# A change to a kernel

A Trainium2 kernel in raw Bass. Each change is traced through the code before it is run; then its result is given, and at the end why.

## The inputs

From the reference program:

~~~python
kernel_name = 'mk_adaln_d1_jaxref_r8_61d2ea'
~~~

The reference program's inputs, by name, type and shape:

~~~text
L0_attn_x: float32 [4, 512, 128]
L0_attn_Wd_q_w: float32 [128, 64]
L0_attn_Wd_q_b: float32 [64]
L0_attn_Wu_q_w: float32 [64, 128]
L0_attn_Wu_q_b: float32 [128]
L0_attn_Wq_r_w: float32 [64, 128]
L0_attn_Wq_r_b: float32 [128]
L0_attn_Wk_r_w: float32 [128, 128]
L0_attn_Wk_r_b: float32 [128]
L0_attn_Wd_kv_w: float32 [128, 64]
L0_attn_Wd_kv_b: float32 [64]
L0_attn_Wu_k_w: float32 [64, 128]
L0_attn_Wu_k_b: float32 [128]
L0_attn_Wu_v_w: float32 [64, 128]
L0_attn_Wu_v_b: float32 [128]
L0_attn_Wo_w: float32 [128, 128]
L0_attn_Wo_b: float32 [128]
L0_ffn_Wg: float32 [128, 8]
L0_ffn_W1: float32 [8, 128, 512]
L0_ffn_b1: float32 [8, 512]
L0_ffn_W2: float32 [8, 512, 128]
L0_ffn_b2: float32 [8, 128]
L0_c: float32 [4, 128]
L0_wmod: float32 [128, 768]
~~~

## The kernel

This version passes the check below. Parts that the changes do not touch are left out, as marked.

~~~python
import numpy as np
import concourse.bass as bass
from concourse import mybir
from contextlib import ExitStack
NB, L, D = 4, 512, 128
NT = NB * L
NH, HD = 16, 8
DC = 64
TC = L // 128
NS = NB * NH // 4
NE, FF, CAP = 8, 512, 2
TOP = NT * CAP // NE
FC = FF // 128
SC = TOP // 128
SCALE = 1.0 / 12.0
EPS = 1e-5
PART_Q = [0, 0, 0, 1, 1, 2]
PART_K = [1, 0, 2, 0, 1, 0]
PR = 8 * len(PART_Q)
HW = D + NE + D
ROUNDS = 15
CHUNKS, SLOT_BANK = ((0, 2), (2, NE)), (2, 6)
M_GA, M_SB, M_CB, M_GB = range(4)
def build(nc, t, out):
    fp32, bf16, fp16, i32 = mybir.dt.float32, mybir.dt.bfloat16, mybir.dt.float16, mybir.dt.int32
    ACT = mybir.ActivationFunctionType
    ALU = mybir.AluOpType
    AX = mybir.AxisListType
    ds = bass.ds
    qs_dram = nc.dram_tensor("q_parts", [NB, len(PART_Q), 2, HD, 8, L], bf16, kind="Internal").ap()
    ks_dram = nc.dram_tensor("k_parts", [NB, len(PART_Q), 2, HD, 8, L], bf16, kind="Internal").ap()
    rows_dram = nc.dram_tensor("rows", [NT, HW], fp32, kind="Internal").ap()
    ctx = ExitStack()
    with ctx:
        def sb(name, shape, dt=fp32):
            return ctx.enter_context(nc.sbuf_tensor(name, shape, dt))
        def sem(name):
            return ctx.enter_context(nc.semaphore(name))
        X = sb("X", [128, NB * TC, D])
# ... lines 40 to 63 left out
        MQ, EK = (sb(n, [128, 2, 2, L], bf16) for n in ("MQ", "EK"))
        MK, EQ = (sb(n, [128, 2, 2, 2, L], bf16) for n in ("MK", "EQ"))
# ... lines 66 to 69 left out
        PT = big[:, :].rearrange("p (u j c q) -> p u j c q", u=2, j=4, c=TC)
        VA = sb("VA", [128, 2, TC, 4, 32])
# ... lines 72 to 74 left out
        def carve():
            at = [0]
            def view(*shape, dt=fp32):
                n = int(np.prod(shape)) * (4 if dt in (fp32, i32) else 2) // 4
                v = big[:, at[0]:at[0] + n]
                at[0] += n
                assert at[0] <= 2 * 4 * TC * L
                v = v if dt == fp32 else v.bitcast(dt)
                names = "abcd"[:len(shape)]
                return v.rearrange(f"p ({' '.join(names)}) -> p {' '.join(names)}", **dict(zip(names, shape)))
            return view
        view = carve()
# ... lines 87 to 91 left out
        def flat(buf, letters):
            axes = " ".join(letters)
            return buf[:].rearrange(f"p {axes} -> p ({axes})")
# ... lines 95 to 99 left out
        rw = sb("rw", [128, NB * TC, D + NE])
# ... lines 101 to 103 left out
        ge = sb("ge", [128, NB * TC * NE])
        stat2, mv2 = sb("stat2", [128, NB * TC, 6]), sb("mv2", [128, NB * TC, 2])
        var2, rstd2 = sb("var2", [128, NB * TC]), sb("rstd2", [128, NB * TC])
        view = carve()
        NSEG = 128 // NE
        sv, junk, gt, eq, ep, sel, pp = (view(128) for _ in range(7))
        cnt3, cnt_gt = (view(4, dt=fp16)[:, 0:w] for w in (3, 1))
        reach3, ge3 = view(3), view(3, 128)
        reached, lim, lim1 = (view(1) for _ in range(3))
        cand3, base, found = view(3, dt=i32), view(1, dt=i32), view(1, dt=i32)
        posi, posa, posb = (view(128, dt=i32) for _ in range(3))
        posa_h, posb_h = view(128, dt=fp16), view(128, dt=fp16)
        one_a, one_b = view(128, 16, dt=fp16), view(128, 32, dt=fp16)
        slots = view(NE * 32)
        assert NSEG * 128 == NT
        ex = sb("ex", [128, 2, SC, HW])
        w1s, w2s = sb("w1s", [D, 2, FF]), sb("w2s", [128, 2, FC, D])
        view = carve()
        exT, hid, yb, gg, ys = view(2, TOP), view(2, FC, TOP), view(2, SC, D), view(2, SC, D), view(2, SC, D)
        idx = sb("idx", [128, NE, SC], i32)
        b1c, b2r = sb("b1c", [128, NE, FC]), sb("b2r", [128, NE, D])
        same_e, lower = sb("same_e", [128, 128], fp16), sb("lower", [128, 128])
        scale_t, cand_t = sb("scale_t", [128, ROUNDS]), sb("cand_t", [128, ROUNDS + 1, 3], i32)
        iota32, tok16 = sb("iota32", [128, 32], fp16), sb("tok16", [128, NSEG], fp16)
        ones = sb("ones", [128, 128])
        ps = ctx.enter_context(nc.psum_tensor("ps", [128, 8, 512], fp32))
        l_x = [sem(f"l_x{b}") for b in range(NB)]
        l_id, l_w, l_tab, l_c = sem("l_id"), sem("l_w"), sem("l_tab"), sem("l_c")
        s_silu, s_mod, s_modc, s_modr = sem("s_silu"), sem("s_mod"), sem("s_modc"), sem("s_modr")
        s_stat, s_ln = sem("s_stat"), sem("s_ln")
        s_const = sem("s_const")
        s_rstd, s_xn = sem("s_rstd"), sem("s_xn")
        s_T, s_hT, s_CT, s_ct, s_V, s_vd = (sem(n) for n in ("s_T", "s_hT", "s_CT", "s_ct", "s_V", "s_vd"))
        s_held = sem("s_held")
# ... lines 138 to 153 left out
        s_st2, s_v2, s_r2, s_xn2, s_xm2, s_h2 = (
            sem(n) for n in ("s_st2", "s_v2", "s_r2", "s_xn2", "s_xm2", "s_h2"))
        s_h2t, s_h2e, s_lg, s_gl, s_ge, s_g1, s_g = (
            sem(n) for n in ("s_h2t", "s_h2e", "s_lg", "s_gl", "s_ge", "s_g1", "s_g"))
        w_out, w_row = sem("w_out"), sem("w_row")
        w_gb = sem("w_gb")
        l_top = sem("l_top")
        s_cnt, s_tot, s_cand, s_sig, s_sel, s_selp, s_tk = (
            sem(n) for n in ("s_cnt", "s_tot", "s_cand", "s_sig", "s_sel", "s_selp", "s_tk"))
        s_one_ab, s_slot, s_idx, s_ones = sem("s_one_ab"), sem("s_slot"), sem("s_idx"), sem("s_ones")
        l_w1 = [sem(f"l_w1_{u}") for u in range(2)]
        l_w2 = [sem(f"l_w2_{u}") for u in range(2)]
        g_in = [sem(f"g_in{u}") for u in range(2)]
        w_sc = [sem(f"w_sc{u}") for u in range(2)]
        s_gt, s_gx, s_gg, s_up, s_gelu, s_dn, s_yb, s_yo = (
            sem(n) for n in ("s_gt", "s_gx", "s_gg", "s_up", "s_gelu", "s_dn", "s_yb", "s_yo"))
        block = ctx.enter_context(nc.Block())
        @block.sync
        def _(sp):
# ... lines 173 to 182 left out
            sp.dma_start(sin_t[:], t["sin"]).then_inc(l_tab, 16)
            sp.dma_start(bv_row[:], t["brow"][0:1, :].to_broadcast([128, D])).then_inc(l_tab, 16)
            sp.dma_start(bo_row[:], t["brow"][1:2, :].to_broadcast([128, D])).then_inc(l_tab, 16)
            sp.dma_start(wo[:], t["wo"]).then_inc(l_tab, 16)
            sp.dma_start(wg[:], t["wg"]).then_inc(l_tab, 16)
            for dst, src in ((b1c, "b1c"), (same_e, "same_e"), (lower, "lower"), (scale_t, "scale_t"), (cand_t, "cand_t"),
                             (iota32, "iota32"), (tok16, "tok16")):
                sp.dma_start(dst[:], t[src]).then_inc(l_top, 16)
            sp.dma_start(b2r[:], t["b2"].unsqueeze(0).to_broadcast([128, NE, D])).then_inc(l_top, 16)
            def store_parts(b, u):
                for buf, dram, order, done, w in ((kp, ks_dram, PART_K, s_kl, w_k),
                                                  (qp, qs_dram, PART_Q, s_ql, w_q)):
                    sp.wait_ge(done, b + 1)
                    places = dram[b].rearrange("j a d h t -> (a d h) j t")
                    for p in range(3):
                        at = [j for j in range(len(order)) if order[j] == p]
                        step = at[1] - at[0] if len(at) > 1 else 1
                        sp.dma_start(
                            places[:, at[0]:at[-1] + 1:step, :],
                            buf[:, u, p, :].unsqueeze(1).to_broadcast([128, len(at), L])).then_inc(w[u], 16)
            def load_group(s, kbuf, qbuf, slot, done):
                for buf, part in ((kbuf, ks_dram), (qbuf, qs_dram)):
                    for half in range(2):
                        if isinstance(s, int):
                            src = part[s // 4:s // 4 + 1, :, half, :, 2 * (s % 4):2 * (s % 4) + 2, :]
                        else:
                            src = part[ds(s // 4, 1), :, half, :, ds((s % 4) * 2, 2), :]
                        rows = slice(64 * half, 64 * half + PR)
                        sp.dma_start(buf[rows, slot, half] if buf in (MK, EQ) else buf[rows, slot],
                                     src.rearrange("o j d i t -> (o j) d (i t)")).then_inc(done, 16)
            def load_max(s, slot):
                sp.wait_ge(s_parts, s + 1)
                for half in range(2):
                    for p in range(3):
                        r = 64 * half + PR + p
                        sp.dma_start(EQ[r:r + 1, slot, half].rearrange("p i q -> p (i q)"),
                                     mxp[8 * half:8 * half + 8, slot, p, :]).then_inc(l_e[slot], 16)
            def step(s, u, more_max=True, more=True):
                if more_max:
                    sp.wait_ge(s_mx, 8 * (s + 2))
                    load_group(s + 3, MK, MQ, 1 - u, l_m[1 - u])
                if more:
                    if not (isinstance(s, int) and s == 0):
                        sp.wait_ge(s_sc, 16 * s)
                    load_group(s + 1, EK, EQ, 1 - u, l_e[1 - u])
                    load_max(s + 1, 1 - u)
# ... lines 229 to 252 left out
            sp.wait_ge(s_gate, 2)
            for b in range(NB):
                sp.dma_start(
                    rows_dram[b * L:(b + 1) * L, D + NE:HW].rearrange("(c p) d -> p c d", p=128),
                    modrow[:, b:b + 1, M_GB * D:(M_GB + 1) * D].to_broadcast([128, TC, D])).then_inc(w_gb, 16)
            for b in range(NB):
                sp.wait_ge(s_x2, b + 1)
                sp.dma_start(out[b].rearrange("(c p) d -> p c d", p=128),
                             x2[:, b * TC:(b + 1) * TC, :]).then_inc(w_out, 16)
            sp.wait_ge(s_g, NB)
            sp.dma_start(rows_dram[:, 0:D + NE].rearrange("(n p) d -> p n d", p=128), rw[:]).then_inc(w_row, 16)
            def load_expert(e, u):
                if isinstance(e, int):
                    a, b = t["w1"][e], t["w2"][e]
                else:
                    a = t["w1"][ds(e, 1)].rearrange("o h f -> (o h) f")
                    b = t["w2"][ds(e, 1)].rearrange("o f h -> (o f) h")
                    sp.wait_ge(s_up, (e - 1) * FC)
                sp.dma_start(w1s[:, u, :], a).then_inc(l_w1[u], 16)
                if not isinstance(e, int):
                    sp.wait_ge(s_dn, e - 1)
                sp.dma_start(w2s[:, u, :, :], b.rearrange("(c p) h -> p c h", p=128)).then_inc(l_w2[u], 16)
# ... lines 275 to 280 left out
        def _(pool):
            for s_ in (s_kt, s_qt, s_kf, s_u, s_qad, s_qf):
                pool.sem_inc(s_, 1)
            for s_ in (*w_k, *w_q):
                pool.sem_inc(s_, 16)
            nc.gpsimd.memset(mhalf[:], -0.5).then_inc(s_const, 1)
            pool.wait_ge(s_const, 1)
            for b in range(NB):
                t4 = slice(b * TC, (b + 1) * TC)
                pool.wait_ge(s_ln, b + 1)
                nc.gpsimd.tensor_tensor(rstd[:, t4], var[:, t4], mhalf[:, t4], ALU.pow).then_inc(s_rstd, 1)
            nc.gpsimd.memset(EK[:], 1.0).then_inc(s_one, 1)
            for buf in (MQ, MK, EQ):
                nc.gpsimd.memset(buf[:], 0.0).then_inc(s_one, 1)
            nc.gpsimd.memset(VA[:], 0.0).then_inc(s_prep, 1)
            pool.wait_ge(s_prep, 1)
            nc.gpsimd.memset(VA[:, :, :, :, HD:HD + 1], 1.0).then_inc(s_prep, 1)
            nc.gpsimd.memset(ones[:], 1.0).then_inc(s_ones, 1)
            nc.gpsimd.memset(wg_wide[:], 0.0).then_inc(s_prep, 1)
            pool.wait_ge(s_prep, 3)
            pool.wait_ge(l_tab, 96)
            nc.gpsimd.tensor_copy(wg_wide[:, 15:143].rearrange("p (e s) -> p e s", e=NE)[:, :, 0:1],
                                  wg[:].unsqueeze(2)).then_inc(s_prep, 1)
            with pool.Fori(0, NB // 2) as it:
                for u in range(2):
                    b = it * 2 + u
                    pool.wait_ge(s_qt, b + 2)
                    nc.gpsimd.tensor_tensor(qad[:], qcs[:], qss[:], ALU.add).then_inc(s_qad, 1)
                    pool.wait_ge(s_qad, b + 2)
                    pool.wait_ge(s_u, b + 2)
                    nc.gpsimd.tensor_tensor(qf[:], qad[:], qu[:], ALU.add).then_inc(s_qf, 1)
                    pool.wait_ge(s_qf, b + 2)
                    pool.wait_ge(s_qh, b + 1)
                    nc.gpsimd.tensor_tensor(qr[:], qf[:], qp[:, u, 0, :], ALU.subtract).then_inc(s_qr, 1)
                    pool.wait_ge(s_qm, b + 1)
                    nc.gpsimd.tensor_tensor(qp[:, u, 2, :], qr[:], qp[:, u, 1, :], ALU.subtract).then_inc(s_ql, 1)
            pool.wait_ge(s_prep, 2)
            def values(s, u):
                if not (isinstance(s, int) and s < 2):
                    pool.wait_ge(s_pv, s - 1)
                pool.sem_inc(s_held, 1)
                src = (Vall[:, s // 4, s % 4] if isinstance(s, int)
                       else Vall[:, ds(s // 4, 1), ds(s % 4, 1)].rearrange("p a b c d -> p (a b c) d"))
                nc.gpsimd.tensor_copy(VA[:, u, :, :, 0:HD],
                                      src.rearrange("p c (j d) -> p c j d", d=HD)).then_inc(s_va, 1)
            def max_parts(s, u):
# ... lines 327 to 329 left out
                pool.sem_inc(s_held, 1)
                nc.gpsimd.tensor_copy(mxp[:, u, 0, :], mxn[:]).then_inc(s_pp, 1)
                pool.wait_ge(s_pp, 3 * s + 1)
                nc.gpsimd.tensor_tensor(mxr[:], mxn[:], mxp[:, u, 0, :], ALU.subtract).then_inc(s_pp, 1)
                pool.wait_ge(s_pp, 3 * s + 2)
                pool.sem_inc(s_held, 1)
                nc.gpsimd.tensor_copy(mxp[:, u, 1, :], mxr[:]).then_inc(s_pp, 1)
                pool.wait_ge(s_pp, 3 * s + 3)
                nc.gpsimd.tensor_tensor(mxp[:, u, 2, :], mxr[:], mxp[:, u, 1, :],
# ... lines 339 to 346 left out
            nc.gpsimd.tensor_tensor(xv, xv, bo_g[:].unsqueeze(2).to_broadcast([128, NB, TC, D]),
                                    ALU.add).then_inc(s_xb, 1)
            with pool.Fori(1, NS // 2 - 1) as it:
                values(it * 2, 0)
# ... lines 351 to 355 left out
            def rstd_2(b):
                t4 = slice(b * TC, (b + 1) * TC)
                pool.wait_ge(s_v2, b + 1)
                nc.gpsimd.tensor_tensor(rstd2[:, t4], var2[:, t4], mhalf[:, 0:TC], ALU.pow).then_inc(s_r2, 1)
            def shift_2(b):
                pool.wait_ge(s_xm2, b + 1)
                nc.gpsimd.tensor_tensor(rw[:, b * TC:(b + 1) * TC, 0:D], xn2[:, b % 2],
                                        modrow[:, b:b + 1, M_SB * D:(M_SB + 1) * D].to_broadcast([128, TC, D]),
                                        ALU.add).then_inc(s_h2, 1)
            rstd_2(0)
            rstd_2(1)
            shift_2(0)
            rstd_2(2)
            values(15, 1)
            shift_2(1)
            shift_2(2)
            rstd_2(3)
            out_rows = out.rearrange("b l d -> (b l) d")
            def gather(e):
                if e >= 2:
                    pool.wait_ge(s_gg, e - 1)
                for c in range(SC):
                    pool.indirect_dma_start(
                        out=ex[:, e % 2, c, :], out_offset=None, in_=rows_dram,
                        in_offset=bass.IndirectOffsetOnAxis(ap=idx[:, e, c:c + 1], axis=0)).then_inc(g_in[e % 2], 16)
            def scatter(e):
                pool.wait_ge(s_yo, e + 1)
                if e > 0:
                    pool.wait_ge(w_sc[(e - 1) % 2], (e - 1) // 2 * 64 + 64)
                for c in range(SC):
                    pool.indirect_dma_start(
                        out=out_rows, out_offset=bass.IndirectOffsetOnAxis(ap=idx[:, e, c:c + 1], axis=0),
                        in_=ys[:, e % 2, c, :], in_offset=None, compute_op=ALU.add).then_inc(w_sc[e % 2], 16)
            pool.wait_ge(w_gb, 16 * NB)
            pool.wait_ge(w_row, 16)
# ... lines 391 to 401 left out
        def _(act):
            act.wait_ge(l_c, 32)
            nc.scalar.activation(se[:, 0, :], cT[:], ACT.Exp, scale=-1.0).then_inc(s_silu, 1)
            def modrow_out(b):
                act.wait_ge(s_mod, b + 2)
                nc.scalar.activation(modrow[:, b, :], ps[:, 2 + b % 2, :], ACT.Copy).then_inc(s_modr, 1)
# ... lines 408 to 410 left out
            def h_out(b):
                act.wait_ge(s_T, b + 1)
                nc.scalar.activation(hT[:, b, :], ps[:, 6 + b % 2, :], ACT.Identity,
                                     bias=modcol[:, 0, b:b + 1], scale=modcol[:, 1, b:b + 1]).then_inc(s_hT, 1)
            def ct_out(b):
                act.wait_ge(s_CT, b + 1)
                nc.scalar.activation(ct[:, b, :], ps[:, b % 2, :], ACT.Identity, bias=bcol[:, 0:1]).then_inc(s_ct, 1)
# ... lines 418 to 441 left out
            def max_out(s):
                act.wait_ge(s_mt, s + 1)
                if not (isinstance(s, int) and s == 0):
                    act.wait_ge(s_parts, s)
                nc.scalar.activation(mxn[:], ps[0:16, 7, 0:128], ACT.Copy).then_inc(s_mn, 1)
            def out_copy(s):
                act.wait_ge(s_pv, s + 1)
                if not (isinstance(s, int) and s == 0):
                    act.wait_ge(s_ot, s)
                nc.scalar.activation(osb[:], ps[:, 6, :], ACT.Copy).then_inc(s_oe, 1)
            def gates_out(b):
                act.wait_ge(s_gl, b + 1)
                cols = slice(b * TC * NE, (b + 1) * TC * NE)
                nc.scalar.activation(ge[:, cols], ps[:, 1, cols], ACT.Exp, scale=-1.0).then_inc(s_ge, 1)
            def step(s, u, prev=True, more_max=True, last=False):
                for n in range(16):
# ... lines 458 to 490 left out
            def gelu(e, u):
                if not (isinstance(e, int) and e < 2):
                    act.wait_ge(s_dn, e - 1)
                for f in range(FC):
                    act.wait_ge(s_up, e * FC + f + 1)
                    bias = b1c[:, e, f:f + 1] if isinstance(e, int) else b1c[:, ds(e, 1), f]
                    nc.scalar.activation(hid[:, u, f, :], ps[:, 1 + f, :], ACT.Gelu, bias=bias).then_inc(s_gelu, 1)
# ... lines 498 to 503 left out
        def _(dve):
# ... lines 505 to 510 left out
            def moments(b):
                t4 = slice(b * TC, (b + 1) * TC)
                dve.wait_ge(l_x[b], 16)
                for n in range(b * TC, (b + 1) * TC):
                    ins = nc.vector.bn_stats(stat[:, n, :], X[:, n, :])
                ins.then_inc(s_stat, 1)
                dve.wait_ge(s_stat, 2 * b + 1)
                for n in range(b * TC, (b + 1) * TC):
                    ins = nc.vector.bn_aggr(mv[:, n, :], stat[:, n, :])
                ins.then_inc(s_stat, 1)
                dve.wait_ge(s_stat, 2 * b + 2)
                nc.vector.tensor_scalar_add(var[:, t4], mv[:, t4, 1], EPS).then_inc(s_ln, 1)
            def norm(b):
                dve.wait_ge(s_rstd, b + 1)
                for n in range(b * TC, (b + 1) * TC):
                    ins = nc.vector.tensor_scalar(xn[:, n, :], X[:, n, :], mv[:, n, 0:1], rstd[:, n:n + 1],
                                                  ALU.subtract, ALU.mult)
                ins.then_inc(s_xn, 1)
# ... lines 529 to 555 left out
            def values_out(b):
                dve.wait_ge(s_V, b + 1)
                nc.vector.tensor_tensor(
                    Vall[:, b], ps[:, 4 + b % 2, :].rearrange("p (c g d) -> p g c d", c=TC, g=4),
                    bv_row[:].rearrange("p (g d) -> p g d", g=4).unsqueeze(2).to_broadcast([128, 4, TC, 32]),
                    ALU.add).then_inc(s_vd, 1)
# ... lines 562 to 567 left out
            with dve.Fori(0, NB // 2) as it:
                for u in range(2):
# ... lines 570 to 573 left out
                    nc.vector.scalar_tensor_tensor(out=kss[:], in0=ps[:, 3, :], scalar=bcol[:, 6:7], in1=sin_t[:],
                                                   op0=ALU.add, op1=ALU.mult).then_inc(s_kt, 1)
                    dve.wait_ge(s_kt, b + 2)
                    nc.vector.tensor_tensor(kad[:], kcs[:], kss[:], ALU.add).then_inc(s_kad, 1)
                    dve.wait_ge(s_kad, b + 1)
                    dve.wait_ge(s_kc, b + 1)
                    nc.vector.scalar_tensor_tensor(out=kf[:], in0=ps[:, 5, :], scalar=bcol[:, 4:5], in1=kad[:],
                                                   op0=ALU.add, op1=ALU.add).then_inc(s_kf, 1)
                    dve.wait_ge(s_qAB, b + 1)
                    dve.wait_ge(s_qad, b + 1)
                    nc.vector.scalar_tensor_tensor(out=qcs[:], in0=ps[:, 6, :], scalar=bcol[:, 2:3], in1=cos_t[:],
                                                   op0=ALU.add, op1=ALU.mult)
                    nc.vector.scalar_tensor_tensor(out=qss[:], in0=ps[:, 7, :], scalar=bcol[:, 3:4], in1=sin_t[:],
                                                   op0=ALU.add, op1=ALU.mult).then_inc(s_qt, 1)
                    dve.wait_ge(s_kh, b + 1)
                    nc.vector.tensor_tensor(kr[:], kf[:], kp[:, u, 0, :], ALU.subtract).then_inc(s_kr, 1)
                    dve.wait_ge(s_km, b + 1)
                    nc.vector.tensor_tensor(kp[:, u, 2, :], kr[:], kp[:, u, 1, :], ALU.subtract).then_inc(s_kl, 1)
            def normed(s):
                dve.wait_ge(s_ot, s + 1)
                o = ps[:, 7, :].rearrange("p (a d) -> p a d", d=32)
                nc.vector.reciprocal(rs[:].unsqueeze(2), o[:, :, HD:HD + 1]).then_inc(s_rs, 1)
                dve.wait_ge(s_rs, s + 1)
                dst = (An[:, s // 4, :, s % 4, :] if isinstance(s, int) else
                       An[:, ds(s // 4, 1), :, ds(s % 4, 1), :].rearrange("p a q g c -> p (a q g) c"))
                nc.vector.tensor_tensor(
                    dst.rearrange("p q (j d) -> p q j d", d=HD),
                    o.rearrange("p (q j) d -> p q j d", j=4)[:, :, :, 0:HD],
                    rs[:].rearrange("p (q j) -> p q j", j=4).unsqueeze(3).to_broadcast([128, TC, 4, HD]),
                    ALU.mult).then_inc(s_no, 1)
            def maxima(s, u, n):
                if n == 0 and not (isinstance(s, int) and s < 2):
                    dve.wait_ge(s_mt, s - 1)
                dve.wait_ge(s_mx, 8 * s + n + 1)
                nc.vector.tensor_reduce(mx[:, u, :].rearrange("p (h a) -> p h a", h=2)[:, :, n],
                                        ps[:, 2 * (n % 2):2 * (n % 2) + 2, :], AX.X, ALU.max,
                                        negate=True).then_inc(s_mxd, 1)
            def step(s, u, prev=True, more_max=True):
                for n in range(8):
                    if more_max:
                        maxima(s + 2, u, n)
                    if n == 5 and prev:
                        normed(s - 2)
            def residual(b):
                t4 = range(b * TC, (b + 1) * TC)
                rows = slice(b * TC, (b + 1) * TC)
                dve.wait_ge(s_y, b + 1)
                nc.vector.tensor_tensor(x2[:, rows], ps[:, 1, :].rearrange("p (c d) -> p c d", c=TC),
                                        X[:, rows, :], ALU.add).then_inc(s_x2, 1)
                dve.wait_ge(s_x2, b + 1)
                for n in t4:
                    ins = nc.vector.bn_stats(stat2[:, n, :], x2[:, n, :])
                ins.then_inc(s_st2, 1)
                dve.wait_ge(s_st2, b * 2 + 1)
                for n in t4:
                    ins = nc.vector.bn_aggr(mv2[:, n, :], stat2[:, n, :])
                ins.then_inc(s_st2, 1)
                dve.wait_ge(s_st2, b * 2 + 2)
                nc.vector.tensor_scalar_add(var2[:, rows], mv2[:, rows, 1], EPS).then_inc(s_v2, 1)
            def normed_2(b):
                dve.wait_ge(s_r2, b + 1)
                if b >= 2:
                    dve.wait_ge(s_h2, b - 1)
                for c in range(TC):
                    n = b * TC + c
                    ins = nc.vector.tensor_scalar(xn2[:, b % 2, c, :], x2[:, n, :], mv2[:, n, 0:1], rstd2[:, n:n + 1],
                                                  ALU.subtract, ALU.mult)
                ins.then_inc(s_xn2, 1)
                dve.wait_ge(s_xn2, b + 1)
                nc.vector.tensor_tensor(xn2[:, b % 2], xn2[:, b % 2],
                                        modrow[:, b:b + 1, M_CB * D:(M_CB + 1) * D].to_broadcast([128, TC, D]),
                                        ALU.mult).then_inc(s_xm2, 1)
                if b == NB - 1:
                    dve.wait_ge(s_xm2, b + 1)
                    dve.wait_ge(s_h2, b)
                    nc.vector.tensor_tensor(rw[:, b * TC:(b + 1) * TC, 0:D], xn2[:, b % 2],
                                            modrow[:, b:b + 1, M_SB * D:(M_SB + 1) * D].to_broadcast([128, TC, D]),
                                            ALU.add).then_inc(s_h2, 1)
            def a_out(b):
                dve.wait_ge(s_aT, b + 1)
                if b >= 2:
                    dve.wait_ge(s_y, b - 1)
                nc.vector.tensor_copy(aT[:, b % 2, :], ps[:, 0, :]).then_inc(s_aTe, 1)
            def h2_out(b):
                dve.wait_ge(s_h2t, b + 1)
                if b >= 2:
                    dve.wait_ge(s_gl, b - 1)
                nc.vector.tensor_copy(h2T[:, b % 2, :], ps[:, 2, :]).then_inc(s_h2e, 1)
            def gates_in(b):
                cols = slice(b * TC * NE, (b + 1) * TC * NE)
                dve.wait_ge(s_ge, b + 1)
                nc.vector.tensor_scalar_add(ge[:, cols], ge[:, cols], 1.0).then_inc(s_g1, 1)
                dve.wait_ge(s_g1, b + 1)
                nc.vector.reciprocal(rw[:, b * TC:(b + 1) * TC, D:D + NE],
                                     ge[:, cols].rearrange("p (n e) -> p n e", e=NE)).then_inc(s_g, 1)
            for n in range(8):
                maxima(0, 0, n)
            for n in range(8):
                maxima(1, 1, n)
            step(0, 0, prev=False)
            step(1, 1, prev=False)
            with dve.Fori(1, NS // 2 - 1) as it:
                step(it * 2, 0)
                step(it * 2 + 1, 1)
# ... lines 678 to 683 left out
            normed_2(0)
            normed(12)
            residual(2)
            normed_2(1)
            h2_out(0)
            normed_2(2)
            h2_out(1)
            normed(13)
            normed(14)
            gates_in(0)
            h2_out(2)
            gates_in(1)
            normed(15)
            a_out(3)
            residual(3)
            normed_2(3)
            gates_in(2)
            h2_out(3)
            dve.wait_ge(s_sig, 1)
            nc.vector.tensor_scalar_add(junk, sv, 1.0).then_inc(s_sig, 1)
            dve.wait_ge(l_top, 16 * 8)
            dve.wait_ge(s_sig, 2)
            nc.vector.reciprocal(sv, junk)
            nc.vector.memset(base, 0)
            nc.vector.tensor_copy(cand3, cand_t[:, 0, :]).then_inc(s_sig, 1)
            gates_in(3)
            dve.wait_ge(s_sig, 3)
            with dve.Fori(0, ROUNDS // 5) as it:
                for v in range(5):
                    k = it * 5 + v
                    for j in range(3):
                        ins = nc.vector.tensor_scalar(ge3[:, j, :], sv, cand3[:, j:j + 1].bitcast(fp32), None, ALU.is_ge,
                                                      ALU.add, accum_out=cnt3[:, j:j + 1])
                    ins.then_inc(s_cnt, 1)
                    dve.wait_ge(s_tot, k + 1)
                    nc.vector.tensor_scalar(reach3, ps[:, 0, 0:3], float(TOP), None, ALU.is_ge, ALU.add,
                                            accum_out=reached).then_inc(s_cand, 1)
                    dve.wait_ge(s_cand, k * 3 + 1)
                    nc.vector.tensor_scalar(found, reached, scale_t[:, ds(k, 1)], None, ALU.mult).then_inc(s_cand, 1)
                    dve.wait_ge(s_cand, k * 3 + 2)
                    nc.vector.scalar_tensor_tensor(
                        out=cand3, in0=cand_t[:, ds(k + 1, 1), :].rearrange("p o j -> p (o j)"), scalar=base,
                        in1=found.to_broadcast([128, 3]), op0=ALU.bitwise_xor, op1=ALU.bitwise_xor)
                    nc.vector.tensor_tensor(base, base, found, ALU.bitwise_xor).then_inc(s_cand, 1)
                    dve.wait_ge(s_cand, k * 3 + 3)
            step_ = [0]
            def link(ins):
                step_[0] += 1
                ins.then_inc(s_tk, 1)
                dve.wait_ge(s_tk, step_[0])
            link(nc.vector.tensor_scalar(gt, sv, base.bitcast(fp32), None, ALU.is_gt, ALU.add, accum_out=cnt_gt))
            link(nc.vector.tensor_scalar(eq, sv, base.bitcast(fp32), None, ALU.is_equal))
            dve.wait_ge(s_ones, 1)
            nc.vector.tensor_tensor_scan(ep, ones[:], eq, 0.0, ALU.mult, ALU.add).then_inc(s_sel, 1)
            dve.wait_ge(s_selp, 1)
            link(nc.vector.tensor_scalar(lim1, ps[:, 0, 0:1], -1.0, float(TOP), ALU.mult, ALU.add))
            link(nc.vector.tensor_tensor(lim, lim1, ps[:, 0, 1:2], ALU.subtract))
            link(nc.vector.scalar_tensor_tensor(out=junk, in0=ep, scalar=lim, in1=eq, op0=ALU.is_le, op1=ALU.mult))
            link(nc.vector.tensor_tensor(sel, junk, gt, ALU.add))
            nc.vector.tensor_tensor_scan(pp, ones[:], sel, 0.0, ALU.mult, ALU.add).then_inc(s_sel, 1)
            dve.wait_ge(s_selp, 2)
            nc.vector.scalar_tensor_tensor(out=junk, in0=pp, scalar=ps[:, 0, 2:3], in1=sel, op0=ALU.add,
                                           op1=ALU.mult).then_inc(s_sel, 1)
            dve.wait_ge(s_selp, 3)
            link(nc.vector.tensor_scalar(posi, ps[:, 1, 0:128], -1.0, None, ALU.add))
# ... lines 749 to 752 left out
            def rows_up(e, u):
                dve.wait_ge(s_gt, e + 1)
                nc.vector.tensor_copy(exT[:, u, :], ps[:, 0, :]).then_inc(s_gx, 1)
            def factors(e, u):
                if not (isinstance(e, int) and e < 2):
                    dve.wait_ge(s_yo, e - 1)
                g = ex[:, u, :, D + e:D + e + 1] if isinstance(e, int) else ex[:, u, :, ds(e + D, 1)]
                nc.vector.tensor_tensor(gg[:, u], ex[:, u, :, D + NE:HW], g.to_broadcast([128, SC, D]),
                                        ALU.mult).then_inc(s_gg, 1)
            for n, (first, last) in enumerate(CHUNKS):
                t16 = slice(first * NSEG, last * NSEG)
# ... lines 764 to 783 left out
            def gated(e, u):
                dve.wait_ge(s_dn, e + 1)
                b2v = b2r[:, e:e + 1, :] if isinstance(e, int) else b2r[:, ds(e, 1), :]
                nc.vector.tensor_tensor(yb[:, u], ps[:, 5 + u, :].rearrange("p (c d) -> p c d", c=SC),
                                        b2v.to_broadcast([128, SC, D]), ALU.add).then_inc(s_yb, 1)
                dve.wait_ge(s_yb, e + 1)
                dve.wait_ge(s_gg, e + 1)
                if not (isinstance(e, int) and e < 2):
                    dve.wait_ge(w_sc[u], (e // 2) * 64)
                nc.vector.tensor_tensor(ys[:, u], yb[:, u], gg[:, u], ALU.mult).then_inc(s_yo, 1)
            rows_up(1, 1)
            factors(1, 1)
# ... lines 796 to 804 left out
        def _(pe):
# ... lines 806 to 810 left out
            def modrows(b):
                if b >= 2:
                    pe.wait_ge(s_modr, b - 1)
                mm(ps[:, 2 + b % 2, :], se[:, 3, b:b + 1].to_broadcast([D, 128]), wmod[:, 2 * D:6 * D],
                   start=True, stop=True).then_inc(s_mod, 1)
# ... lines 816 to 863 left out
            def max_unit(s, u, n):
                i, qc = n // 4, n % 4
                if n == 0:
                    pe.wait_ge(l_m[u], (s // 2 + 1) * 64)
                if not (isinstance(s, int) and 8 * s + n < 2):
                    pe.wait_ge(s_mxd, 8 * s + n - 1)
                for half in range(2):
                    ins = mm(ps[:, 2 * (n % 2) + half, :], MQ[:, u, i, qc * 128:(qc + 1) * 128], MK[:, u, half, i, :],
                             start=True, stop=True)
                ins.then_inc(s_mx, 1)
            def max_turn(s, u):
                pe.wait_ge(s_mxd, 8 * s + 8)
                if not (isinstance(s, int) and s < 4):
                    pe.wait_ge(s_no, s - 3)
                if not (isinstance(s, int) and s == 0):
                    pe.wait_ge(s_mn, s)
                nc.tensor.transpose(ps[0:16, 7, 0:128], mx[:, u, :], ident[:]).then_inc(s_mt, 1)
            def exp_unit(s, u, n):
                i, kc, half = n // 8, (n // 2) % 4, n % 2
                if n == 0:
                    pe.wait_ge(l_e[u], (s // 2 + 1) * 160)
                if not (isinstance(s, int) and 16 * s + n < 2):
                    pe.wait_ge(s_ex, 16 * s + n - 1)
                mm(ps[:, 4 + half, :], EK[:, u, i, kc * 128:(kc + 1) * 128], EQ[:, u, half, i, :],
                   start=True, stop=True).then_inc(s_sc, 1)
# ... lines 889 to 902 left out
            def out_turn(s):
                pe.wait_ge(s_oe, s + 1)
                pe.wait_ge(s_mn, s + 4 if not isinstance(s, int) else min(s + 4, NS))
                if not (isinstance(s, int) and s == 0):
                    pe.wait_ge(s_no, s)
                for c in range(TC):
                    ins = nc.tensor.transpose(ps[:, 7, c * 128:(c + 1) * 128], osb[:, c * 128:(c + 1) * 128], ident[:])
                ins.then_inc(s_ot, 1)
            def turn_a(b):
                pe.wait_ge(s_no, 4 * b + 4)
                if b >= 1:
                    pe.wait_ge(s_aTe, b)
                for c in range(TC):
                    ins = nc.tensor.transpose(ps[:, 0, c * 128:(c + 1) * 128],
                                              An[:, b, c].rearrange("p g d -> p (g d)"), ident[:])
                ins.then_inc(s_aT, 1)
            def project(b):
                pe.wait_ge(s_aTe, b + 1)
                if b >= 1:
                    pe.wait_ge(s_x2, b)
                if b == NB - 1:
                    pe.wait_ge(s_ge, b)
                for c in range(TC):
                    ins = mm(ps[:, 1, c * 128:(c + 1) * 128], aT[:, b % 2, c * 128:(c + 1) * 128],
                             wo_g[:, b, :], start=True, stop=True)
                ins.then_inc(s_y, 1)
            def turn_h(b):
                pe.wait_ge(s_h2, b + 1)
                if b >= 1:
                    pe.wait_ge(s_h2e, b)
                for c in range(TC):
                    ins = nc.tensor.transpose(ps[:, 2, c * 128:(c + 1) * 128], rw[:, b * TC + c, 0:D], ident[:])
                ins.then_inc(s_h2t, 1)
            def route(b):
# ... lines 937 to 944 left out
                if b >= 1:
                    pe.wait_ge(s_ge, b)
                for c in range(TC):
                    n = b * TC + c
# ... lines 949 to 951 left out
            def beside_14(n):
                for at, stage, b in ((0, turn_a, 0), (1, project, 0), (2, turn_a, 1), (4, project, 1),
                                     (5, turn_a, 2), (7, project, 2)):
                    if n == at:
                        stage(b)
            def step(s, u, prev=True, prev2=True, more_max=True, turn=True, beside=None):
                for n in range(8):
                    if n == 1 and turn:
# ... lines 960 to 1011 left out
            with pe.Fori(0, ROUNDS // 5) as it:
                for v in range(5):
                    pe.wait_ge(s_cnt, it * 5 + v + 1)
                    mm(ps[:, 0, 0:3], same_e[:], cnt3, start=True, stop=True).then_inc(s_tot, 1)
            pe.wait_ge(s_sel, 1)
            mm(ps[:, 0, 0:1], same_e[:], cnt_gt, start=True, stop=True)
            mm(ps[:, 0, 1:2], lower[:], ep[:, 127:128], start=True, stop=True).then_inc(s_selp, 1)
            pe.wait_ge(s_sel, 2)
            mm(ps[:, 0, 2:3], lower[:], pp[:, 127:128], start=True, stop=True).then_inc(s_selp, 1)
            pe.wait_ge(s_sel, 3)
            nc.tensor.transpose(ps[:, 1, 0:128], junk, ident[:]).then_inc(s_selp, 1)
            def turn(e, u):
                pe.wait_ge(g_in[u], (e // 2 + 1) * 64)
                if not (isinstance(e, int) and e == 0):
                    pe.wait_ge(s_gx, e)
                for c in range(SC):
                    ins = nc.tensor.transpose(ps[:, 0, c * 128:(c + 1) * 128], ex[:, u, c, 0:D], ident[:])
                ins.then_inc(s_gt, 1)
            for n, (first, last) in enumerate(CHUNKS):
                pe.wait_ge(s_one_ab, n + 1)
# ... lines 1032 to 1042 left out
            def up(e, u, chunks):
                if 0 in chunks:
                    pe.wait_ge(s_gx, e + 1)
                    pe.wait_ge(l_w1[u], (e // 2 + 1) * 16)
                for f in chunks:
                    if not (isinstance(e, int) and e == 0):
                        pe.wait_ge(s_gelu, (e - 1) * FC + f + 1)
                    mm(ps[:, 1 + f, :], w1s[:, u, f * 128:(f + 1) * 128], exT[:, u, :],
                       start=True, stop=True).then_inc(s_up, 1)
            def down(e, u):
                pe.wait_ge(s_gelu, e * FC + FC)
                pe.wait_ge(l_w2[u], (e // 2 + 1) * 16)
                if not (isinstance(e, int) and e < 2):
                    pe.wait_ge(s_yb, e - 1)
                for c in range(SC):
                    for f in range(FC):
                        ins = mm(ps[:, 5 + u, c * 128:(c + 1) * 128], hid[:, u, f, c * 128:(c + 1) * 128],
                                 w2s[:, u, f, :], start=f == 0, stop=f == FC - 1)
                ins.then_inc(s_dn, 1)
            def expert(e, u):
                up(e, u, range(1, FC - 1))
                turn(e + 1, 1 - u)
                up(e, u, range(FC - 1, FC))
                up(e + 1, 1 - u, range(1))
                down(e, u)
# ... lines 1068 to 1076 left out
def tables():
    ids = np.arange(D // 2, dtype=np.float32)
    theta = (np.float32(10000.0) ** (np.float32(-2.0) * ids) / np.float32(D // 2)).astype(np.float32)
    r = np.arange(L, dtype=np.float32)[None, :] * theta[:, None]
    cos, sin = np.repeat(np.cos(r), 2, 0), np.repeat(np.sin(r), 2, 0)
    sin[0::2] *= -1.0
    return cos.astype(np.float32), sin.astype(np.float32)
def kernel(**inputs):
# ... lines 1085 to 1095 left out
    arrays = {
# ... lines 1097 to 1106 left out
        "cos": cos[order], "sin": sin[order],
        "wo": a["Wo_w"][vorder, :],
        "wg": a["Wg"],
        "ident": np.eye(128, dtype=np.float32),
        "w1": a["W1"], "w2": a["W2"], "b2": a["b2"],
        "b1c": a["b1"].reshape(NE, FC, 128).transpose(2, 0, 1),
        "same_e": (seg[:, None] == seg[None, :]).astype(np.float16),
        "lower": ((seg[:, None] == seg[None, :]) & (part[:, None] < part[None, :])).astype(np.float32),
        "scale_t": np.tile(2.0 ** (2 * np.arange(ROUNDS - 1, -1, -1)), (128, 1)).astype(np.float32),
        "cand_t": np.tile(np.append(np.arange(1, 4) * 4 ** np.arange(ROUNDS - 1, -1, -1)[:, None], [[0, 0, 0]], 0),
                          (128, 1, 1)).astype(np.int32),
        "iota32": np.tile(np.arange(32), (128, 1)).astype(np.float16),
        "tok16": (np.arange(128 // NE)[None, :] * 128 + part[:, None]).astype(np.float16),
    }
    arrays = {k: np.ascontiguousarray(v) for k, v in arrays.items()}
    nc = bacc.Bacc("TRN2", target_bir_lowering=False, num_devices=1)
    t = {k: nc.dram_tensor("in_" + k, list(v.shape), mybir.dt.from_np(v.dtype), kind="ExternalInput").ap()
         for k, v in arrays.items()}
    out = nc.dram_tensor("out", [NB, L, D], mybir.dt.float32, kind="ExternalOutput").ap()
# ... lines 1126 to 1129 left out
~~~

## The check

Each version is built for the chip and then run in the instruction-level simulator with its race detector on. The run must end, and the outputs must be finite and agree with the reference within bounds. A version can fail by a data race, a semaphore race, a deadlock, NaN or inf, wrong values, a read of memory that it has not written, or a refusal by the build. The simulator fills memory that was never written with NaN and refuses most reads of bytes that still belong to an earlier tile.

## Change 1, to the kernel above

~~~diff
--- before.py
+++ after.py
@@ -19,6 +19,7 @@
 PR = 8 * len(PART_Q)
 HW = D + NE + D
 ROUNDS = 15
+EXACT = 10
 CHUNKS, SLOT_BANK = ((0, 2), (2, NE)), (2, 6)
 M_GA, M_SB, M_CB, M_GB = range(4)
 def build(nc, t, out):
@@ -110,7 +111,7 @@
         cnt3, cnt_gt = (view(4, dt=fp16)[:, 0:w] for w in (3, 1))
         reach3, ge3 = view(3), view(3, 128)
         reached, lim, lim1 = (view(1) for _ in range(3))
-        cand3, base, found = view(3, dt=i32), view(1, dt=i32), view(1, dt=i32)
+        cand, next4, found = view(2, 4, dt=i32), view(4), view(1, dt=i32)
         posi, posa, posb = (view(128, dt=i32) for _ in range(3))
         posa_h, posb_h = view(128, dt=fp16), view(128, dt=fp16)
         one_a, one_b = view(128, 16, dt=fp16), view(128, 32, dt=fp16)
@@ -123,9 +124,9 @@
         idx = sb("idx", [128, NE, SC], i32)
         b1c, b2r = sb("b1c", [128, NE, FC]), sb("b2r", [128, NE, D])
         same_e, lower = sb("same_e", [128, 128], fp16), sb("lower", [128, 128])
-        scale_t, cand_t = sb("scale_t", [128, ROUNDS]), sb("cand_t", [128, ROUNDS + 1, 3], i32)
+        scale_t, cand_t = sb("scale_t", [128, ROUNDS]), sb("cand_t", [128, ROUNDS + 1, 4], i32)
         iota32, tok16 = sb("iota32", [128, 32], fp16), sb("tok16", [128, NSEG], fp16)
-        ones = sb("ones", [128, 128])
+        ones, minus1 = sb("ones", [128, 128]), sb("minus1", [128, 128])
         ps = ctx.enter_context(nc.psum_tensor("ps", [128, 8, 512], fp32))
         l_x = [sem(f"l_x{b}") for b in range(NB)]
         l_id, l_w, l_tab, l_c = sem("l_id"), sem("l_w"), sem("l_tab"), sem("l_c")
@@ -160,6 +161,7 @@
         l_top = sem("l_top")
         s_cnt, s_tot, s_cand, s_sig, s_sel, s_selp, s_tk = (
             sem(n) for n in ("s_cnt", "s_tot", "s_cand", "s_sig", "s_sel", "s_selp", "s_tk"))
+        s_next, s_reach, s_found = sem("s_next"), sem("s_reach"), sem("s_found")
         s_one_ab, s_slot, s_idx, s_ones = sem("s_one_ab"), sem("s_slot"), sem("s_idx"), sem("s_ones")
         l_w1 = [sem(f"l_w1_{u}") for u in range(2)]
         l_w2 = [sem(f"l_w2_{u}") for u in range(2)]
@@ -259,7 +261,7 @@
                 sp.wait_ge(s_x2, b + 1)
                 sp.dma_start(out[b].rearrange("(c p) d -> p c d", p=128),
                              x2[:, b * TC:(b + 1) * TC, :]).then_inc(w_out, 16)
-            sp.wait_ge(s_g, NB)
+            sp.wait_ge(s_g, 1)
             sp.dma_start(rows_dram[:, 0:D + NE].rearrange("(n p) d -> p n d", p=128), rw[:]).then_inc(w_row, 16)
             def load_expert(e, u):
                 if isinstance(e, int):
@@ -296,6 +298,7 @@
             pool.wait_ge(s_prep, 1)
             nc.gpsimd.memset(VA[:, :, :, :, HD:HD + 1], 1.0).then_inc(s_prep, 1)
             nc.gpsimd.memset(ones[:], 1.0).then_inc(s_ones, 1)
+            nc.gpsimd.memset(minus1[:], -1.0).then_inc(s_g1, 1)
             nc.gpsimd.memset(wg_wide[:], 0.0).then_inc(s_prep, 1)
             pool.wait_ge(s_prep, 3)
             pool.wait_ge(l_tab, 96)
@@ -370,6 +373,11 @@
             shift_2(1)
             shift_2(2)
             rstd_2(3)
+            pool.wait_ge(s_ge, NB)
+            nc.gpsimd.tensor_tensor(ge[:], ge[:], ones[:], ALU.add).then_inc(s_g1, 1)
+            pool.wait_ge(s_g1, 2)
+            nc.gpsimd.tensor_tensor(rw[:, :, D:D + NE], ge[:].rearrange("p (n e) -> p n e", e=NE),
+                                    minus1[:].rearrange("p (n e) -> p n e", e=NE), ALU.pow).then_inc(s_g, 1)
             out_rows = out.rearrange("b l d -> (b l) d")
             def gather(e):
                 if e >= 2:
@@ -659,13 +667,6 @@
                 if b >= 2:
                     dve.wait_ge(s_gl, b - 1)
                 nc.vector.tensor_copy(h2T[:, b % 2, :], ps[:, 2, :]).then_inc(s_h2e, 1)
-            def gates_in(b):
-                cols = slice(b * TC * NE, (b + 1) * TC * NE)
-                dve.wait_ge(s_ge, b + 1)
-                nc.vector.tensor_scalar_add(ge[:, cols], ge[:, cols], 1.0).then_inc(s_g1, 1)
-                dve.wait_ge(s_g1, b + 1)
-                nc.vector.reciprocal(rw[:, b * TC:(b + 1) * TC, D:D + NE],
-                                     ge[:, cols].rearrange("p (n e) -> p n e", e=NE)).then_inc(s_g, 1)
             for n in range(8):
                 maxima(0, 0, n)
             for n in range(8):
@@ -690,42 +691,53 @@
             h2_out(1)
             normed(13)
             normed(14)
-            gates_in(0)
             h2_out(2)
-            gates_in(1)
             normed(15)
             a_out(3)
             residual(3)
             normed_2(3)
-            gates_in(2)
             h2_out(3)
             dve.wait_ge(s_sig, 1)
             nc.vector.tensor_scalar_add(junk, sv, 1.0).then_inc(s_sig, 1)
             dve.wait_ge(l_top, 16 * 8)
             dve.wait_ge(s_sig, 2)
             nc.vector.reciprocal(sv, junk)
-            nc.vector.memset(base, 0)
-            nc.vector.tensor_copy(cand3, cand_t[:, 0, :]).then_inc(s_sig, 1)
-            gates_in(3)
+            nc.vector.tensor_copy(cand[:, 0], cand_t[:, 0, :]).then_inc(s_sig, 1)
             dve.wait_ge(s_sig, 3)
-            with dve.Fori(0, ROUNDS // 5) as it:
+            def counts(now):
+                for j in range(3):
+                    ins = nc.vector.tensor_scalar(ge3[:, j, :], sv, now[:, j:j + 1].bitcast(fp32), None, ALU.is_ge,
+                                                  ALU.add, accum_out=cnt3[:, j:j + 1])
+                ins.then_inc(s_cnt, 1)
+            def reach(k):
+                dve.wait_ge(s_tot, k + 1)
+                nc.vector.tensor_scalar(reach3, ps[:, 0, 0:3], float(TOP), None, ALU.is_ge, ALU.add,
+                                        accum_out=reached).then_inc(s_reach, 1)
+                dve.wait_ge(s_reach, k + 1)
+            assert 2 * (EXACT + 1) <= 24
+            with dve.Fori(0, EXACT // 5) as it:
                 for v in range(5):
                     k = it * 5 + v
-                    for j in range(3):
-                        ins = nc.vector.tensor_scalar(ge3[:, j, :], sv, cand3[:, j:j + 1].bitcast(fp32), None, ALU.is_ge,
-                                                      ALU.add, accum_out=cnt3[:, j:j + 1])
-                    ins.then_inc(s_cnt, 1)
-                    dve.wait_ge(s_tot, k + 1)
-                    nc.vector.tensor_scalar(reach3, ps[:, 0, 0:3], float(TOP), None, ALU.is_ge, ALU.add,
-                                            accum_out=reached).then_inc(s_cand, 1)
-                    dve.wait_ge(s_cand, k * 3 + 1)
-                    nc.vector.tensor_scalar(found, reached, scale_t[:, ds(k, 1)], None, ALU.mult).then_inc(s_cand, 1)
-                    dve.wait_ge(s_cand, k * 3 + 2)
+                    counts(cand[:, 0])
+                    nc.vector.tensor_tensor(next4, cand_t[:, ds(k + 1, 1), :].rearrange("p o j -> p (o j)"),
+                                            cand[:, 0, 3:4].to_broadcast([128, 4]), ALU.add).then_inc(s_next, 1)
+                    reach(k)
+                    dve.wait_ge(s_next, k + 1)
                     nc.vector.scalar_tensor_tensor(
-                        out=cand3, in0=cand_t[:, ds(k + 1, 1), :].rearrange("p o j -> p (o j)"), scalar=base,
-                        in1=found.to_broadcast([128, 3]), op0=ALU.bitwise_xor, op1=ALU.bitwise_xor)
-                    nc.vector.tensor_tensor(base, base, found, ALU.bitwise_xor).then_inc(s_cand, 1)
-                    dve.wait_ge(s_cand, k * 3 + 3)
+                        out=cand[:, 0], in0=reached.to_broadcast([128, 4]), scalar=scale_t[:, ds(k, 1)], in1=next4,
+                        op0=ALU.mult, op1=ALU.add).then_inc(s_cand, 1)
+                    dve.wait_ge(s_cand, k + 1)
+            for k in range(EXACT, ROUNDS):
+                now, then = cand[:, (k - EXACT) % 2], cand[:, (k - EXACT + 1) % 2]
+                counts(now)
+                reach(k)
+                nc.vector.tensor_scalar(found, reached, scale_t[:, k:k + 1], None, ALU.mult).then_inc(s_found, 1)
+                dve.wait_ge(s_found, k - EXACT + 1)
+                nc.vector.scalar_tensor_tensor(
+                    out=then, in0=cand_t[:, k + 1, :], scalar=now[:, 3:4], in1=found.to_broadcast([128, 4]),
+                    op0=ALU.bitwise_xor, op1=ALU.bitwise_xor).then_inc(s_cand, 1)
+                dve.wait_ge(s_cand, k + 1)
+            base = then[:, 3:4]
             step_ = [0]
             def link(ins):
                 step_[0] += 1
@@ -1113,7 +1125,7 @@
         "same_e": (seg[:, None] == seg[None, :]).astype(np.float16),
         "lower": ((seg[:, None] == seg[None, :]) & (part[:, None] < part[None, :])).astype(np.float32),
         "scale_t": np.tile(2.0 ** (2 * np.arange(ROUNDS - 1, -1, -1)), (128, 1)).astype(np.float32),
-        "cand_t": np.tile(np.append(np.arange(1, 4) * 4 ** np.arange(ROUNDS - 1, -1, -1)[:, None], [[0, 0, 0]], 0),
+        "cand_t": np.tile(np.append(np.array([1, 2, 3, 0]) * 4 ** np.arange(ROUNDS - 1, -1, -1)[:, None], [[0] * 4], 0),
                           (128, 1, 1)).astype(np.int32),
         "iota32": np.tile(np.arange(32), (128, 1)).astype(np.float16),
         "tok16": (np.arange(128 // NE)[None, :] * 128 + part[:, None]).astype(np.float16),
~~~

### Trace

1. Inventory, in diff order.
- `EXACT = 10` is added.
- `cand3, base` become `cand` [128,2,4] i32 and `next4` [128,4] fp32, carved from `big`.
- `cand_t` becomes [128,16,4], and `minus1` [128,128] is added.
- `s_next, s_reach, s_found` are added.
- SP waits `s_g` 1 instead of NB.
- Pool gains a memset of `minus1` (`s_g1`), then an add and a pow over `ge` into `rw` after `rstd_2(3)`.
- `gates_in` and its four calls leave the Vector queue.
- The threshold search is rewritten as 10 looped and 5 unrolled rounds.
- The host `cand_t` gets a fourth column of zeros.

2. Space. `minus1` adds 512 bytes and `cand_t` adds 16·4 = 64 bytes per partition. The carve in `big` goes from 3+1+1 words to 8+4+1, and `assert at[0] <= 2 * 4 * TC * L` allows 16384 words. The largest new-phase views (`ge3` 384, the `one_a`/`one_b` pair 3072, `slots` 256, a few 128s) stay far below that. The full SBUF sum cannot be formed, and growth is small.

3. Host table. `np.array([1,2,3,0]) * 4**...` is 15×4, plus one row `[[0]*4]` gives 16×4, tiled to [128,16,4]. This matches the tile. The maximum is 3·4^14, which fits int32.

4. Are the Pool operands written before use? `ones` is memset with `s_ones`, and Pool never waits on `s_ones`. The `wg_wide` memset follows `ones` and `minus1` on the same queue, and `pool.wait_ge(s_prep, 3)` needs its increment. The Trainium skill's GPSIMD page warns that consecutive Pool instructions do not order the cores. Here a completion is waited on, and each core takes its share in order, so the earlier memsets are finished. For `minus1` there is also `pool.wait_ge(s_g1, 2)`: memset gives 1, the add gives 2.

5. Gate arithmetic. `ge` has 4·4·8 = 128 columns, equal to `ones`. `pool.wait_ge(s_ge, NB)` covers all four `gates_out`. The in-place add increments `s_g1`, the pow waits for 2, and writes `rw[:, :, D:D + NE]` as [128,16,8]. (1+e)^-1 replaces the reciprocal. All operands are SBUF, legal for Pool, and pow already runs there for `rstd`. The base exceeds 1, so no NaN arises from it.

6. Does `s_g >= 1` still cover every byte of `rw`? The only increment is the pow. It follows `s_ge` 4, which needs gates of b=3, which follow `turn_h(3)` with `pe.wait_ge(s_h2, b + 1)` = 4. All `rw[...,0:D]` writers are therefore done, and the pow covers all rows.

7. Could Pool block itself? `s_h2` 4 comes from `normed_2(3)` on Vector, which needs `s_r2` 4 (`rstd_2(3)`, already issued) and `s_h2` 3 (`shift_2(2)`, issued). Vector does not wait on any Pool gate work. Gathers come later and wait `w_row`, which SP gives after `s_g`. There is no cycle.

8. Removed Vector waits are `s_ge` 1, 2, 3, 4 and `s_g1` 1..4. What leaned on them? `residual(3)` reads bank 1 after `s_y`, and `project(3)` itself has `pe.wait_ge(s_ge, b)` = 3. `h2_out` keeps its `s_gl` waits. `residual(2)` precedes `h2_out(0)`, which precedes routing of b=0.

9. Remaining consumer: `nc.tensor.transpose(ps[:, 1, 0:128], junk, ident[:])` writes bank 1, which `gates_out(3)` reads on ScalarE (columns 96 to 127). Formerly `gates_in(3)` waited for `s_ge` 4 before the first `s_cnt`. Now the chain is ScalarE → `dve.wait_ge(s_sig, 1)` → `s_cnt` … `s_sel` 3 → transpose. That orders the read only if ScalarE issues `gates_out(3)` before the instruction that first raises `s_sig`. Those calls lie in left-out lines, as do PE's last lines before the search. The point stays open; printed lines show no break, only a lost redundant or essential wait.

10. Initial state. `tensor_copy(cand[:, 0], cand_t[:, 0, :])` gives {1,2,3,0}·4^14 after `l_top` 128. The increment takes `s_sig` to 3, and the wait for 3 also covers the reciprocal into `sv` ahead of it.

11. Round k=0: `counts` reads columns 0..2 as fp32 bits, `s_cnt` = 1. `next4` = cand_t[1] + base(0), `s_next` = 1. `reach(0)` waits `s_tot` 1, writes `reached`, waits `s_reach` 1. Then cand = reached·4^14 + next4, whose column 3 is the new base. `s_cand` = 1 is waited. Can this write overtake readers of `cand[:, 0]`? `s_tot` required the last count; `s_next` required the `next4` reader.

12. Middle k=5: waits are 6 on every semaphore. `next4` is rewritten only after `s_cand` 5, so its previous reader is done. `reached` and `cnt3` are likewise protected by `s_cand` and `s_tot`.

13. Is fp32 exact at k=9? Candidates for round 10 are multiples of 4^4 = 2^8 below 2^30, so 22 bits are needed. The Vector ALU is exact below 2^24 significant units, and scaling by powers of two keeps this. The addends occupy disjoint digits, matching xor. Output conversion to i32 is of an integer value.

14. Exact-bit tail: k=10 now=0, then=1; k=11 now=1, then=0; k=14 now=0, then=1. `s_found` waits run 1..5, `s_cand` 11..15. The xor reads i32 `cand_t`, i32 `now[:,3:4]`, and i32 `found`, the operand types used before. `then` was last read two rounds earlier, closed by `s_tot`. After k=14, cand_t[15]=0 leaves base^found in `cand[:,1,3]`, which is `base`; `s_cand` 15 is waited before its first reader.

15. PE trips: 3·5 = 15 waits on `s_cnt`, against 10+5 increments; `s_tot` ends at 15. PE's next write of bank 0 follows `counts` of the next round, after `reach` completed. The `cnt_gt` matmul follows `s_sel` 1. Balanced.

16. Weighing: arithmetic, counts, shapes and visible orderings hold. The riskiest new access is Pool's read of `ge`, `ones` and `minus1`, closed by `s_ge` NB, `s_prep` 3 and `s_g1` 2. The one residue is bank 1 between `gates_out(3)` and the late transpose, which would be a data race if the unseen ScalarE order put it after the `s_sig` producer. The forecast leans to a pass.

Verdict before the run: it passes the check (chance of passing: 69 in 100).

### Result

The version failed with a data race.

~~~text
PsumBankConflict: PSUM bank conflict (core 0): PE WRITE(ps) and the earlier Activation READ(ps) both use PSUM bank 1, partitions 0-31, and nothing orders them: the earlier instruction is Activation instruction #326 and engine PE is only synchronized with Activation instructions through #325.
Prior Instruction I-1260 : ACT Activation wait:S[s_gl]>=4 out=[dt.float32@ge_set+96:[[128, 128], [1, 32]]] in=[dt.float32@ps_set+608:[[4096, 128], [1, 32]], 0, -1, 0] func=ActivationFunctionType.Exp  update:S[s_ge]++1
Current Instruction I-3085 :  PE Matmult wait:S[s_sel]>=3 out=[dt.float32@ps_set+512:[[4096, 128], [1, 128]]] in=[dt.float32@ident_set:[[128, 128], [1, 128]], dt.float32@big_set+128:[[16384, 128], [1, 128]]] start_tensor_calc=True stop_tensor_calc=True is_transpose=True tile_size=(128, 128) tile_position=(0, 0)  update:S[s_selp]++1
~~~

## Trying a fix

Step 9 left this fault open: I-1260, Activation #326, is `gates_out(3)` reading bank 1 after `s_gl` 4, and I-3085 is PE's transpose after `s_sel` 3, synchronized only through #325. PE itself must wait for `s_ge` NB; Pool's new wait does not cover it.

~~~diff
--- before.py
+++ after.py
@@ -1032,4 +1032,5 @@
             mm(ps[:, 0, 2:3], lower[:], pp[:, 127:128], start=True, stop=True).then_inc(s_selp, 1)
             pe.wait_ge(s_sel, 3)
+            pe.wait_ge(s_ge, NB)
             nc.tensor.transpose(ps[:, 1, 0:128], junk, ident[:]).then_inc(s_selp, 1)
             def turn(e, u):
~~~

The fourth `s_ge` increment is the completion of `gates_out(3)`, so the transpose follows its read, and the Vector read of bank 1 follows through `s_selp` 3. The activation needs only the earlier routing matmuls, so no cycle appears. No count or space changes. The message came late in the selection, which suggests the search orderings hold; hidden faults in the expert phase or wrong values remain the smaller risk. Chance of passing: 90 in 100.

The patched version passed the check.

The run confirms that the added wait cures the race; it was not run on a chip. It adds one wait, and the transpose can no longer overlap the last gate read. "PE itself must wait" is too strong: a Vector wait for `s_ge` NB before its third `s_sel` increment would also carry the order. "needs only the earlier routing matmuls" rests partly on left-out lines.

## Why change 1 failed

The Trainium skill's PSUM page says that overlapping accesses by two engines to one bank and quadrant raise an error and spoil data. Before the change, `gates_in(3)` made Vector wait for `s_ge` 4 before the search, so its later `s_cnt` and `s_sel` increments carried that order. On a chip, 15 search rounds lie between the two, so an actual overlap is improbable but not excluded.

The trace in hindsight. Step 9 reached the right pair, the right bank and the right lost wait, then left them open: "printed lines show no break, only a lost redundant or essential wait". Step 16 named the possible race but still leaned to a pass.

The printed code spoke against that. After `h2_out(3)`, the waits printed on the Vector queue up to its last increment of `s_sel` are on `s_sig`, `l_top`, `s_tot`, `s_ones`, `s_selp` and the queue's own counters. None names `s_ge`, and in the printed lines of the failing version only Pool still waits for `s_ge` 4. The old code also placed `gates_in(3)`, with its own wait for `s_ge` 4, after `dve.wait_ge(s_sig, 2)`. That is a weak sign that the last gate read may come after the `s_sig` producer, since `gates_in` needed the `s_ge` wait for its own data in any case. Step 8 listed the removed waits but tested only earlier consumers.

Step 14 is wrong that `then` was last read two rounds earlier: from k=11 on it is the `now` of the round just before. Its `counts` reads are closed by `s_tot` and its xor read by the `s_cand` wait, so no fault follows.

To carry over. When a block with waits moves to another engine, follow each removed semaphore value to every later access that it ordered; in PSUM that takes in reads and writes by another engine to the same bank and quadrant. Name the wait, or the chain of waits and queue order, that still gives the order. If none can be named, count the order as missing.
